# A change to a kernel

A Trainium2 kernel in raw Bass. Each change is traced through the code before it is run; then its result is given, and at the end why.

## The inputs

From the reference program:

~~~python
kernel_name = 'mk_macaron_d1_jaxref_r4_6484c9'
~~~

The reference program's inputs, by name, type and shape:

~~~text
L0_attn_x: float32 [32, 512, 256]
L0_attn_W_in: float32 [256, 32]
L0_attn_b_in: float32 [32]
L0_attn_W_dt1: float32 [256, 64]
L0_attn_b_dt1: float32 [64]
L0_attn_W_dt2: float32 [64, 256]
L0_attn_b_dt2: float32 [256]
L0_attn_A: float32 [1, 1, 256, 16]
L0_attn_D: float32 [256]
L0_ffn_w_gate: float32 [704, 256]
L0_ffn_w_up: float32 [704, 256]
L0_ffn_w_down: float32 [256, 704]
~~~

## The kernel

This version passes the check below. Parts that the changes do not touch are left out, as marked.

~~~python
from contextlib import ExitStack
import concourse.bass as bass
from concourse import mybir
ALU = mybir.AluOpType
ACT = mybir.ActivationFunctionType
AX = mybir.AxisListType
F32 = mybir.dt.float32
F16 = mybir.dt.float16
BF16 = mybir.dt.bfloat16
I32 = mybir.dt.int32
P = 128
BLOCK = 16
LN_EPS = 1e-5
MIN_SCALE = 1e-12
EXP_MASK = 0x7F800000
# ... lines 16 to 29 stand in the diff
    pieces = []
    for word in ORDER.split():
        stage, piece = word.split(".")
# ... lines 33 to 38 left out
        self.sem, self.per_unit = sem, per_unit
    def at(self, unit, n):
        return unit * self.per_unit + n
def first(unit):
    return isinstance(unit, int) and unit == 0
def macaron_program(nc, x, W_in, b_in, W_dt1, b_dt1, W_dt2, b_dt2, A, D, w_gate, w_up, w_down, out):
    NSEQ, L, DM = x.shape
# ... lines 46 to 51 stand in the diff
    HB = F // BLOCK
    FC = -(-F // P)
    WR = 2 * HB
# ... lines 55 to 58 left out
    with ctx:
        def sb(name, shape, dt=F32):
            return ctx.enter_context(nc.sbuf_tensor(name, shape, dt))
        def psum(name, shape, dt=F32):
            return ctx.enter_context(nc.psum_tensor(name, shape, dt))
        def count(name, per_unit=0):
            return Count(ctx.enter_context(nc.semaphore(name)), per_unit)
# ... lines 66 to 73 stand in the diff
        minus_half = sb("minus_half", [P, T])
        wgu = sb("wgu", [P, G, 2, 2 * F], F16)
        wd = sb("wd", [P, 2, FC, DM], F16)
# ... lines 77 to 80 left out
        w_back = sb("w_back", [P, 3])
        A_sb = sb("A_sb", [P, G, N])
# ... lines 83 to 90 stand in the diff
        b_dt2_sb = sb("b_dt2_sb", [P, G])
        x_in = sb("x_in", [P, T, DM])
        x_a = sb("x_a", [P, T, DM])
        x_s = sb("x_s", [P, T, DM])
        x_c = sb("x_c", [P, T, DM])
# ... lines 96 to 105 left out
        recip = sb("recip", [P, T * HB])
        scale_hi = sb("scale_hi", [P, T * HB], BF16)
        scale_lo = sb("scale_lo", [P, T * HB], F16)
# ... lines 109 to 115 stand in the diff
        x_scale_hi = sb("x_scale_hi", [P, T * XB_], BF16)
        x_scale_lo = sb("x_scale_lo", [P, T * XB_], F16)
# ... lines 118 to 126 stand in the diff
        qhT = sb("qhT", [P, 2, 2 * FC, P], F16)
        gate = sb("gate", [P, F])
        hid = sb("hid", [P, T, F])
# ... lines 130 to 132 left out
        s_neg = sb("s_neg", [P, T])
        s_rstd = sb("s_rstd", [P, T])
# ... lines 135 to 149 stand in the diff
        pool_const = count("pool_const")
        dve_const = count("dve_const")
        w_step = count("w_step")
# ... lines 153 to 156 left out
        x_loaded = count("x_loaded", 16)
        stored = count("stored", 16)
# ... lines 159 to 167 stand in the diff
        tr_out = count("tr_out", 2 * T)
# ... lines 169 to 177 stand in the diff
        s_norm = count("s_norm", 2)
        s_xhat = count("s_xhat", T)
        s_start = count("s_start", 2)
        xT_ps = count("xT_ps", G)
# ... lines 182 to 199 stand in the diff
        units = []
        for m in range(2):
            for c in range(G):
                cuts = [(0, bank_rows * WR), (512, (NR - bank_rows) * WR)]
                dst = [wgu[:, c, :, m * F:m * F + bank_rows * WR], wgu[:, c, :, m * F + bank_rows * WR:(m + 1) * F]]
# ... lines 205 to 215 left out
        def _(sp):
            def bcast(v, n):
# ... lines 218 to 225 stand in the diff
            for gi in range(G):
                sp.dma_start(b_dt2_sb[:, gi:gi + 1], b_dt2[gi * P:(gi + 1) * P].rearrange("(p a) -> p a", a=1)
                             ).then_inc(consts_in.sem, 16)
            for m, w in enumerate((w_gate, w_up)):
                if m:
                    sp.wait_ge(w_lo.sem, w_lo.at(0, 2 * G * m))
                src = w.rearrange("(b i) k -> i b k", i=BLOCK)
# ... lines 233 to 255 left out
        def _(pool):
# ... lines 257 to 269 left out
            def norm(unit, var, neg, rstd, nmr, ln, done, xhat):
                pool.wait_ge(ln.sem, ln.at(unit, 10))
                if not first(unit):
                    pool.wait_ge(xhat.sem, xhat.at(unit - 1, T))
                g.tensor_tensor(rstd[:], var[:], minus_half[:], ALU.pow).then_inc(done.sem, 1)
                pool.wait_ge(done.sem, done.at(unit, 1))
                g.tensor_tensor(nmr[:], neg[:], rstd[:], ALU.mult).then_inc(done.sem, 1)
# ... lines 277 to 298 stand in the diff
                    pool.wait_ge(step.sem, step.at(q, at + i))
                    g.tensor_tensor(vals[:, cols], vals[:, cols], magics[:, cols], ALU.add).then_inc(done.sem, 1)
                for i, cols in enumerate(parts):
                    pool.wait_ge(done.sem, done.at(q, base + 1 + i))
                    g.tensor_tensor(grids[:, cols], vals[:, cols], magics[:, cols],
                                    ALU.subtract).then_inc(done.sem, 1)
            def body(it, pieces, pass_a, pass_c):
                unit = {"A": pass_a, "C": pass_c, "S": it - 1}
                for stage, step, k in pieces:
                    if step == "ln" and stage == "S":
                        norm(unit["S"], s_var, s_neg, s_rstd, s_nmr, s_ln, s_norm, s_xhat)
                    elif step == "ln":
# ... lines 311 to 324 stand in the diff
                body(it, order(True, True, True), it * 2 - 2, it * 2 - 1)
# ... lines 326 to 328 left out
        def _(dve):
            v = nc.vector
            def blocks(t, nb, inner):
                return t.rearrange("p (t i b) -> p t i b" if not inner else "p (t i b) -> p t b i", i=BLOCK, b=nb)
            def over_positions(t, nb, groups):
                r = t.rearrange("p (t b) -> p t b", b=nb).unsqueeze(2)
# ... lines 335 to 341 stand in the diff
                                    over_positions(recips[0:rows, part[0] * nb:part[1] * nb], nb, part[1] - part[0]),
                                    ALU.mult).then_inc(step.sem, 1)
# ... lines 344 to 347 left out
                for k, part in enumerate(parts):
                    dve.wait_ge(step.sem, base + 3 + k)
                    v.tensor_scalar(cols(magics, part), cols(magics, part), 1.0, MAGIC, ALU.max,
# ... lines 351 to 363 stand in the diff
                parts = [(0, groups // 2), (groups // 2, groups)]
# ... lines 365 to 367 left out
                v.tensor_reduce(amax[0:rows, 0:ns], src.rearrange("p (t b i) -> p (t b) i", i=BLOCK, b=nb), AX.X,
                                ALU.max, apply_absolute_value=True).then_inc(w_step.sem, 1)
                dve.wait_ge(w_step.sem, base + 1)
                v.tensor_scalar(scale[0:rows, 0:ns], amax[0:rows, 0:ns], 1.0 / 6.0, MIN_SCALE, ALU.mult,
                                ALU.max).then_inc(w_step.sem, 1)
                dve.wait_ge(w_step.sem, base + 2)
                v.reciprocal(recip[0:rows, 0:ns], scale[0:rows, 0:ns]).then_inc(w_step.sem, 1)
                v.tensor_reduce(w_max[0:rows, m:m + 1], scale[0:rows, 0:ns], AX.X, ALU.max).then_inc(w_step.sem, 1)
                dve.wait_ge(w_step.sem, base + 3)
# ... lines 377 to 396 stand in the diff
                v.tensor_scalar(w_exp[:, m:m + 1].bitcast(I32), w_top[:, m:m + 1].bitcast(I32), EXP_MASK, None,
                                ALU.bitwise_and).then_inc(w_step.sem, 1)
                dve.wait_ge(w_step.sem, base + 18)
                v.tensor_scalar(w_up_by[:, m:m + 1].bitcast(I32), w_exp[:, m:m + 1].bitcast(I32), -1.0,
                                (254 + S_UP) * ONE_EXP, ALU.mult, ALU.add).then_inc(w_step.sem, 1)
                back = 2.0 ** -S_UP * (2.0 ** -S_UP * 0.5 if m == 2 else 1.0 / X_UP)
# ... lines 403 to 447 left out
            def parts_of_x(q):
# ... lines 449 to 451 left out
                for k, (a, b) in enumerate(x_halves):
                    dve.wait_ge(grid_x.sem, grid_x.at(q, 3 + k))
                    for part, s in ((0, x_scale_hi), (1, x_scale_lo)):
# ... lines 455 to 467 stand in the diff
                s = slice(a * nb, b * nb)
                rows3 = lambda t: t[:, s].rearrange("p (t b) -> p t b", b=nb)
                for t in (a, a + 1):
                    dve.wait_ge(hid_ready.sem, hid_ready.at(q, t + 1))
# ... lines 472 to 500 stand in the diff
                nb = HB
# ... lines 502 to 564 stand in the diff
                dst = {"A": x_a, "C": x_out}
                seq = it - 1
                for stage, step, k in pieces:
# ... lines 568 to 571 left out
                    elif step == "ln":
# ... lines 573 to 585 stand in the diff
                        parts_of_x(q[stage])
# ... lines 587 to 600 stand in the diff
            with dve.Fori(2, NSEQ) as it:
                body(it, order(True, True, True), it * 2 - 2, it * 2 - 1)
# ... lines 603 to 605 left out
        def _(act):
# ... lines 607 to 623 left out
            def take_h(q, t):
# ... lines 625 to 629 left out
                for part in range(2):
                    act.wait_ge(tr_full.sem, tr_full.at(q, 2 * t + part + 1))
                    a.copy(qhT[:, t % 2, part * FC:(part + 1) * FC], tr_ps[:, 0:FC]).then_inc(tr_out.sem, 1)
            def silu(q, t):
# ... lines 634 to 652 stand in the diff
                    a.activation(soft[:, gi, :], soft[:, gi, :], ACT.Exp, scale=-1.0).then_inc(soft_step.sem, 1)
# ... lines 654 to 663 stand in the diff
                                 scale=A_sb[:, gi, n:n + 1]).then_inc(decay_ready.sem, 1)
            def body(it, pieces, pass_a, pass_c):
                q = {"A": pass_a, "C": pass_c}
                src = {"A": x_in, "C": x_c}
# ... lines 668 to 683 stand in the diff
                        silu(q[stage], k)
                    elif step == "ht":
# ... lines 686 to 693 left out
        def _(pe):
# ... lines 695 to 697 left out
            for u, (m, c, cuts, dst, k) in enumerate(units):
# ... lines 699 to 704 left out
                for r in range(groups):
                    col = r * rows if r < bank_rows or m == 2 else 512 + (r - bank_rows) * rows
                    last = te.transpose(gu_ps[0:k, col:col + rows],
# ... lines 708 to 714 stand in the diff
                    pe.wait_ge(tr_out.sem, tr_out.at(q, n))
                else:
# ... lines 717 to 723 stand in the diff
                    for part in range(2):
                        for c in range(G):
                            last = te.transpose(x_bank(pair)[:, 4 * t + 2 * part + c],
# ... lines 727 to 733 stand in the diff
                        last = te.transpose(tr_ps[:, c], qh[:, part, t, c * P:(c + 1) * P], ident16[:])
                    last.then_inc(tr_full.sem, 1)
# ... lines 736 to 747 left out
            def down(q, t):
# ... lines 749 to 754 left out
                for c in range(FC):
                    for hp, wp in PARTS:
                        begin, end = (c, hp, wp) == (0, 0, 0), (c, hp) == (FC - 1, 1)
                        last = te.matmul(dn_ps[:, 0:DM], qhT[:, t % 2, hp * FC + c], wd[:, wp, c, :],
                                         start=begin, stop=end)
                last.then_inc(dn_ready.sem, 1)
# ... lines 761 to 825 stand in the diff
                        gate_up(q[stage], k)
                    elif step == "ht":
# ... lines 828 to 854 left out
~~~

## The check

Each version is built for the chip and then run in the instruction-level simulator with its race detector on. The run must end, and the outputs must be finite and agree with the reference within bounds. A version can fail by a data race, a semaphore race, a deadlock, NaN or inf, wrong values, a read of memory that it has not written, or a refusal by the build. The simulator fills memory that was never written with NaN and refuses most reads of bytes that still belong to an earlier tile. The race detector takes semaphore waits and drains, with what follows from them, as order. Queue order serves between TensorE's matmuls and transposes, except in the row-tile case below; on another engine it does not order a compute instruction's write after an earlier compute instruction's read, whatever the distance. It also counts as data races, when nothing orders them, two engines on one PSUM bank and 32-partition quadrant, reads included; two matmuls from different row tiles of one tiling mode into one bank and quadrant; and two Pool instructions in which different Q7 cores both read or both write the same 16 partitions, the cores being counted from each operand's start partition. A wait on an engine's compute instruction covers its earlier compute instructions. Most reads of SBUF or PSUM bytes last written under another tensor's name are refused, padding included.

## Change 1, to the kernel above

~~~diff
--- before.py
+++ after.py
@@ -16,14 +16,16 @@
 ONE_EXP = 2.0 ** 23
 MAGIC = 1.5 * 2.0 ** 22
 TIE_DOWN = 1.0 - 2.0 ** -22
+BC_PARTS = 3
 X_UP = 2.0 ** 11
 S_UP = 11
 ORDER = """
-    S.ln A.ln S.proj A.qx S.dt A.qy A.tx0 A.tx1 A.gu0 S.n0 A.hid0 A.gu1 S.n1 A.hid1 A.gu2 A.qh0 S.n2 A.hid2 A.gu3
-    A.qp0 C.ln S.n3 A.hid3 A.ht0 A.ht1 A.dn0 A.qh1 S.n4 A.res0 A.dn1 C.qx S.n5 A.res1 A.qp1 C.qy C.tx0 C.tx1 C.gu0
-    A.ht2 S.n6 C.hid0 A.dn2 C.gu1 A.ht3 S.n7 A.res2 C.hid1 A.dn3 C.gu2 C.qh0 S.n8 C.hid2 C.gu3 A.res3 C.qp0 S.n9
-    C.ht0 C.hid3 C.dn0 C.ht1 C.qh1 S.n10 C.res0 C.dn1 S.n11 C.res1 C.qp1 C.ht2 S.n12 C.dn2 C.ht3 S.n13 C.res2 C.dn3
-    S.n14 C.res3 S.n15 S.n16
+    S.ln A.ln S.proj A.qx S.bc S.dt S.r0 A.qy A.tx0 A.tx1 A.gu0 S.g0 S.r1 A.hid0 A.gu1 S.g1 S.p0 S.r2 A.hid1 A.gu2
+    A.qh0 S.g2 S.p1 S.r3 A.hid2 A.gu3 A.qp0 C.ln S.g3 S.p2 S.r4 A.hid3 A.ht0 A.ht1 A.dn0 A.qh1 S.g4 S.p3 S.r5
+    A.res0 A.dn1 C.qx S.g5 S.p4 S.r6 A.res1 A.qp1 C.qy C.tx0 C.tx1 C.gu0 A.ht2 S.g6 S.p5 S.r7 A.dn2 A.ht3 C.hid0
+    C.gu1 S.g7 S.p6 S.r8 A.res2 C.hid1 A.dn3 C.gu2 C.qh0 S.g8 S.p7 S.r9 C.hid2 C.gu3 A.res3 C.qp0 S.g9 S.p8 S.r10
+    C.ht0 C.hid3 C.dn0 C.ht1 C.qh1 S.g10 S.p9 S.r11 C.res0 C.dn1 S.g11 S.p10 S.r12 C.res1 C.qp1 C.ht2 S.g12 S.p11
+    S.r13 C.dn2 C.ht3 S.g13 S.p12 S.r14 C.res2 C.dn3 S.g14 S.p13 S.r15 C.res3 S.g15 S.p14 S.p15 S.y
 """
 def order(has_a, has_s, has_c):
     has = {"A": has_a, "S": has_s, "C": has_c}
@@ -46,6 +48,7 @@
     F = w_gate.shape[0]
     N = A.shape[3]
     R = W_dt1.shape[1]
+    K3 = BC_PARTS * 2 * N
     T = L // P
     G = DM // P
     XB_ = DM // BLOCK
@@ -66,8 +69,8 @@
         gu_ps = psum("gu_ps", [P, 1536])
         tr_ps = psum("tr_ps", [P, 8, P], F16)
         dn_ps = psum("dn_ps", [P, 512])
-        w_ps = psum("w_ps", [P, G, L])
-        h_ps = psum("h_ps", [P, 2, DM])
+        y_ps = psum("y_ps", [P, G, L])
+        rep_ps = psum("rep_ps", [P, L])
         ident = sb("ident", [P, P])
         ident16 = sb("ident16", [P, P], F16)
         ones = sb("ones", [P, P])
@@ -83,8 +86,10 @@
         inv_A = sb("inv_A", [P, G, N])
         diag_A = sb("diag_A", [P, G, N, P])
         D_rep = sb("D_rep", [P, DM])
-        b_in_rep = sb("b_in_rep", [P, 2 * N])
-        W_in_sb = sb("W_in_sb", [P, G, 2 * N])
+        b_in3 = sb("b_in3", [K3, 1])
+        W_in3 = sb("W_in3", [P, G, K3])
+        is_row = sb("is_row", [K3, 2 * N])
+        pick_row = sb("pick_row", [K3, 2 * N, P], BF16)
         W_dt1_sb = sb("W_dt1_sb", [P, G, R])
         b_dt1_sb = sb("b_dt1_sb", [R, 1])
         W_dt2_sb = sb("W_dt2_sb", [R, DM])
@@ -109,7 +114,7 @@
         row_top = sb("row_top", [P, T])
         row_exp = sb("row_exp", [P, T])
         row_up = sb("row_up", [P, T])
-        row_back = sb("row_back", [P, T])
+        row_back = sb("row_back", [P, 2, T])
         x_amax = sb("x_amax", [P, T * XB_])
         x_scale = sb("x_scale", [P, T * XB_])
         x_recip = sb("x_recip", [P, T * XB_])
@@ -118,9 +123,9 @@
         x_val = sb("x_val", [P, T * DM])
         x_magic = sb("x_magic", [P, T * DM])
         x_grid = sb("x_grid", [P, T * DM], F16)
-        val = sb("val", [P, T * F])
-        magic = sb("magic", [P, T * F])
-        grid = sb("grid", [P, T * F], F16)
+        val = sb("val", [P, 2 * F])
+        magic = sb("magic", [P, 2 * F])
+        grid = sb("grid", [P, 2 * F], F16)
         qx = sb("qx", [P, 2, T, DM], F16)
         qh = sb("qh", [P, 2, T, FC * P], F16)
         qxT = sb("qxT", [P, T // 2, 8, P], F16)
@@ -135,15 +140,18 @@
         s_nmr = sb("s_nmr", [P, T])
         s_xh = sb("s_xh", [P, T, DM])
         xT = sb("xT", [P, G, L])
-        bc = sb("bc", [P, T, 2 * N])
+        bc = sb("bc", [K3, L])
+        bc_rest = sb("bc_rest", [2 * K3 // 3, L])
+        bc_parts = sb("bc_parts", [K3, L], BF16)
         rT = sb("rT", [R, L])
         soft = sb("soft", [P, G, L])
-        lin = sb("lin", [P, G, L])
         dt = sb("dt", [P, G, L])
-        bx = sb("bx", [P, 2, T, DM])
+        B_rep = sb("B_rep", [P, 2, L])
+        C_rep = sb("C_rep", [P, 2, L])
+        bx = sb("bx", [P, 2, G, L])
         decay = sb("decay", [P, 2, G, L])
-        drive = sb("drive", [P, G, L])
         state = sb("state", [P, 2, G, L])
+        c_state = sb("c_state", [P, 2, G, L])
         consts_in = count("consts_in")
         waited = count("waited")
         w_in = count("w_in")
@@ -159,9 +167,9 @@
         f_ln = count("f_ln", 10)
         f_norm = count("f_norm", 2)
         f_xhat = count("f_xhat", T)
-        qx_step = count("qx_step", 15)
+        qx_step = count("qx_step", 13)
         grid_x = count("grid_x", 4)
-        qx_ready = count("qx_ready", 2)
+        qx_ready = count("qx_ready", 4)
         tx_full = count("tx_full", 2)
         tx_out = count("tx_out", 2)
         tr_full = count("tr_full", 2 * T)
@@ -169,9 +177,9 @@
         gu_ready = count("gu_ready", T)
         silu_ready = count("silu_ready", T)
         hid_ready = count("hid_ready", T)
-        qh_step = count("qh_step", 2 * 20)
+        qh_step = count("qh_step", 2 * 18)
         grid_h = count("grid_h", 2 * T)
-        qh_ready = count("qh_ready", T)
+        qh_ready = count("qh_ready", 2 * T)
         dn_ready = count("dn_ready", T)
         ffn_done = count("ffn_done", T)
         s_ln = count("s_ln", 10)
@@ -182,18 +190,21 @@
         xT_ready = count("xT_ready", G)
         bc_ps = count("bc_ps", 1)
         bc_ready = count("bc_ready", 1)
+        bc_step = count("bc_step", 5)
         r_ps = count("r_ps", 1)
         r_ready = count("r_ready", 1)
         z_ps = count("z_ps", G)
         soft_step = count("soft_step", 4 * G)
         dt_ready = count("dt_ready", 2)
-        bx_ready = count("bx_ready", T * N)
-        w_ready = count("w_ready", G * N)
+        rep_full = count("rep_full", 2 * N)
+        rep_out = count("rep_out", 2 * N)
+        bx_ready = count("bx_ready", G * N)
         decay_ready = count("decay_ready", G * N)
         drive_ready = count("drive_ready", G * N)
         state_ready = count("state_ready", G * N)
-        h_ready = count("h_ready", T // 2 * N)
-        y_done = count("y_done", T * N)
+        c_state_ready = count("c_state_ready", G * N)
+        y_added = count("y_added", G * N)
+        y_done = count("y_done", G)
         mats = [(WR, NR, XB_), (WR, NR, XB_), (P, DM // P, HB)]
         bank_rows = 512 // WR
         W_STEPS = 20
@@ -218,8 +229,10 @@
                 return v.rearrange("(a d) -> a d", a=1).broadcast_to([P, n])
             sp.dma_start(A_sb[:], A.rearrange("a b (g p) n -> p (a b g) n", p=P)).then_inc(consts_in.sem, 16)
             sp.dma_start(D_rep[:], bcast(D, DM)).then_inc(consts_in.sem, 16)
-            sp.dma_start(b_in_rep[:], bcast(b_in, 2 * N)).then_inc(consts_in.sem, 16)
-            sp.dma_start(W_in_sb[:], W_in.rearrange("(g p) n -> p g n", p=P)).then_inc(consts_in.sem, 16)
+            for k in range(0, K3, 2 * N):
+                sp.dma_start(b_in3[k:k + 2 * N, :], b_in.rearrange("(p a) -> p a", a=1)).then_inc(consts_in.sem, 16)
+                sp.dma_start(W_in3[:, :, k:k + 2 * N], W_in.rearrange("(g p) n -> p g n", p=P)
+                             ).then_inc(consts_in.sem, 16)
             sp.dma_start(W_dt1_sb[:], W_dt1.rearrange("(g p) n -> p g n", p=P)).then_inc(consts_in.sem, 16)
             sp.dma_start(b_dt1_sb[:], b_dt1.rearrange("(p a) -> p a", a=1)).then_inc(consts_in.sem, 16)
             sp.dma_start(W_dt2_sb[:], W_dt2).then_inc(consts_in.sem, 16)
@@ -277,22 +290,20 @@
             def start(seq):
                 pool.wait_ge(s_xhat.sem, s_xhat.at(seq, T))
                 if not first(seq):
-                    pool.wait_ge(y_done.sem, y_done.at(seq - 1, T * N))
+                    pool.wait_ge(y_done.sem, y_done.at(seq - 1, G))
                 g.tensor_tensor(x_s[:], s_xh[:], D_rep[:].unsqueeze(1).broadcast_to([P, T, DM]),
                                 ALU.mult).then_inc(s_start.sem, 1)
                 pool.wait_ge(s_start.sem, s_start.at(seq, 1))
                 g.tensor_tensor(x_s[:], x_s[:], x_a[:], ALU.add).then_inc(s_start.sem, 1)
             def bx_step(seq, n):
-                if n == 0:
-                    pool.wait_ge(bc_ready.sem, bc_ready.at(seq, 1))
-                if n >= 2:
-                    pool.wait_ge(w_ready.sem, w_ready.at(seq, G * (n - 1)))
-                else:
-                    if not first(seq):
-                        pool.wait_ge(w_ready.sem, w_ready.at(seq - 1, G * (N - 1 + n)))
-                pool.sem_inc(waited.sem, 1)
-                for t in range(T):
-                    g.tensor_scalar(bx[:, n % 2, t, :], s_xh[:, t, :], bc[:, t, n:n + 1], 1.0, ALU.mult,
+                pool.wait_ge(rep_out.sem, rep_out.at(seq, 2 * n + 1))
+                for gi in range(G):
+                    if n >= 2:
+                        pool.wait_ge(state_ready.sem, state_ready.at(seq, G * (n - 2) + gi + 1))
+                    else:
+                        if not first(seq):
+                            pool.wait_ge(state_ready.sem, state_ready.at(seq - 1, G * (N - 2 + n) + gi + 1))
+                    g.tensor_tensor(bx[:, n % 2, gi, :], xT[:, gi, :], B_rep[:, n % 2, :],
                                     ALU.mult).then_inc(bx_ready.sem, 1)
             def round_to_grid(q, step, at, done, base, parts, vals, magics, grids):
                 for i, cols in enumerate(parts):
@@ -311,14 +322,14 @@
                         norm(unit[stage], f_var, f_neg, f_rstd, f_nmr, f_ln, f_norm, f_xhat)
                     elif step == "proj":
                         start(unit["S"])
-                    elif step == "n" and k < N:
+                    elif step == "r":
                         bx_step(unit["S"], k)
                     elif step == "qx":
                         halves = [slice(0, T // 2 * DM), slice(T // 2 * DM, T * DM)]
                         round_to_grid(unit[stage], qx_step, 12, grid_x, 0, halves, x_val, x_magic, x_grid)
                     elif step == "qh":
-                        tiles = [slice(t * F, (t + 1) * F) for t in (2 * k, 2 * k + 1)]
-                        round_to_grid(unit[stage], qh_step, 20 * k + 12, grid_h, 4 * k, tiles, val, magic, grid)
+                        tiles = [slice(t * F, (t + 1) * F) for t in range(2)]
+                        round_to_grid(unit[stage], qh_step, 18 * k + 12, grid_h, 4 * k, tiles, val, magic, grid)
             body(0, order(True, False, False), 0, None)
             body(1, order(True, True, False), 1, None)
             with pool.Fori(2, NSEQ) as it:
@@ -335,7 +346,7 @@
                 return r.broadcast_to([t.shape[0], groups, BLOCK, nb])
             def to_magic(step, rows, parts, nb, source, base, recips, vals, magics):
                 def cols(t, part):
-                    return t[0:rows, part[0] * nb * BLOCK:part[1] * nb * BLOCK]
+                    return t[0:rows, (part[0] - parts[0][0]) * nb * BLOCK:(part[1] - parts[0][0]) * nb * BLOCK]
                 dve.wait_ge(step.sem, base)
                 for k, part in enumerate(parts):
                     v.tensor_tensor(blocks(cols(vals, part), nb, False), source(part),
@@ -351,13 +362,20 @@
                                     ALU.mult).then_inc(step.sem, 1)
             dve.wait_ge(pool_const.sem, 6)
             v.tensor_copy(ident16[:], ident[:]).then_inc(dve_const.sem, 1)
-            dve.wait_ge(consts_in.sem, (7 + G) * 16)
+            v.tensor_tensor(is_row[:], ident[0:K3, 0:2 * N], ident[0:K3, 2 * N:4 * N], ALU.add).then_inc(dve_const.sem, 1)
+            dve.wait_ge(dve_const.sem, 2)
+            v.tensor_tensor(is_row[:], is_row[:], ident[0:K3, 4 * N:6 * N], ALU.add).then_inc(dve_const.sem, 1)
+            dve.wait_ge(dve_const.sem, 3)
+            v.tensor_copy(pick_row[:], is_row[:].unsqueeze(2).broadcast_to([K3, 2 * N, P])).then_inc(dve_const.sem, 1)
+            dve.wait_ge(consts_in.sem, (5 + 2 * BC_PARTS + G) * 16)
             v.reciprocal(inv_A[:], A_sb[:]).then_inc(dve_const.sem, 1)
-            dve.wait_ge(dve_const.sem, 2)
+            dve.wait_ge(dve_const.sem, 5)
             for gi in range(G):
                 for n in range(N):
                     v.tensor_scalar(diag_A[:, gi, n, :], ident[:], inv_A[:, gi, n:n + 1], None,
                                     ALU.mult).then_inc(dve_const.sem, 1)
+            w_val, w_magic = (t[:].rearrange("p a g l -> p (a g l)") for t in (state, decay))
+            w_grid = c_state[:].rearrange("p a g l -> p (a g l)").bitcast(F16)
             for m, (rows, groups, nb) in enumerate(mats):
                 base = W_STEPS * m
                 src = matrix(m)
@@ -377,20 +395,20 @@
                 v.tensor_scalar(recip[0:rows, 0:ns], recip[0:rows, 0:ns], TIE_DOWN, None,
                                 ALU.mult).then_inc(w_step.sem, 1)
                 to_magic(w_step, rows, parts, nb, lambda part: natural[:, part[0]:part[1]], base + 5, recip,
-                         val, magic)
+                         w_val, w_magic)
                 for k, (a, b) in enumerate(parts):
                     c = slice(a * nb * BLOCK, b * nb * BLOCK)
                     dve.wait_ge(w_step.sem, base + 10 + k)
-                    v.tensor_tensor(val[0:rows, c], val[0:rows, c], magic[0:rows, c], ALU.add).then_inc(w_step.sem, 1)
+                    v.tensor_tensor(w_val[0:rows, c], w_val[0:rows, c], w_magic[0:rows, c], ALU.add).then_inc(w_step.sem, 1)
                 for k, (a, b) in enumerate(parts):
                     c = slice(a * nb * BLOCK, b * nb * BLOCK)
                     dve.wait_ge(w_step.sem, base + 12 + k)
-                    v.tensor_tensor(grid[0:rows, c], val[0:rows, c], magic[0:rows, c],
+                    v.tensor_tensor(w_grid[0:rows, c], w_val[0:rows, c], w_magic[0:rows, c],
                                     ALU.subtract).then_inc(w_step.sem, 1)
                 dve.wait_ge(w_step.sem, base + 15)
                 for a, b in parts:
                     v.tensor_tensor(blocks(src[:, a * nb * BLOCK:b * nb * BLOCK], nb, False),
-                                    blocks(grid[0:rows, a * nb * BLOCK:b * nb * BLOCK], nb, False),
+                                    blocks(w_grid[0:rows, a * nb * BLOCK:b * nb * BLOCK], nb, False),
                                     over_positions(scale[0:rows, a * nb:b * nb], nb, b - a),
                                     ALU.mult).then_inc(w_step.sem, 1)
                 dve.wait_ge(w_all.sem, m + 1)
@@ -455,13 +473,13 @@
                         v.tensor_tensor(qx[:, part, a:b, :].rearrange("p t (i b) -> p t i b", b=nb),
                                         blocks(x_grid[:, a * nb * BLOCK:b * nb * BLOCK], nb, False),
                                         over_positions(s[:, a * nb:b * nb], nb, b - a),
-                                        ALU.mult).then_inc(qx_step.sem if part == 0 else qx_ready.sem, 1)
+                                        ALU.mult).then_inc(qx_ready.sem, 1)
             def hidden(q, t):
                 dve.wait_ge(silu_ready.sem, silu_ready.at(q, t + 1))
                 dve.wait_ge(gu_ready.sem, gu_ready.at(q, t + 1))
                 v.scalar_tensor_tensor(hid[:, t, :], gu_ps[:, F:2 * F], w_back[:, 1:2], gate[:], ALU.mult,
                                        ALU.mult).then_inc(hid_ready.sem, 1)
-            def magic_of_h(q, half):
+            def magic_of_h(q, half, back):
                 nb = HB
                 a, b = 2 * half, 2 * half + 2
                 parts = [(a, a + 1), (a + 1, b)]
@@ -472,29 +490,29 @@
                     v.tensor_reduce(amax[:, t * nb:(t + 1) * nb],
                                     hid[:, t, :].rearrange("p (i b) -> p b i", b=nb), AX.X, ALU.max,
                                     apply_absolute_value=True).then_inc(qh_step.sem, 1)
-                dve.wait_ge(qh_step.sem, qh_step.at(q, 20 * half + 2))
+                dve.wait_ge(qh_step.sem, qh_step.at(q, 18 * half + 2))
                 v.tensor_scalar(scale[:, s], amax[:, s], 1.0 / 6.0, MIN_SCALE, ALU.mult,
                                 ALU.max).then_inc(qh_step.sem, 1)
-                dve.wait_ge(qh_step.sem, qh_step.at(q, 20 * half + 3))
+                dve.wait_ge(qh_step.sem, qh_step.at(q, 18 * half + 3))
                 v.reciprocal(recip[:, s], scale[:, s]).then_inc(qh_step.sem, 1)
                 v.tensor_reduce(row_top[:, a:b], rows3(scale), AX.X, ALU.max).then_inc(qh_step.sem, 1)
-                dve.wait_ge(qh_step.sem, qh_step.at(q, 20 * half + 5))
+                dve.wait_ge(qh_step.sem, qh_step.at(q, 18 * half + 5))
                 v.tensor_scalar(row_exp[:, a:b].bitcast(I32), row_top[:, a:b].bitcast(I32), EXP_MASK, None,
                                 ALU.bitwise_and).then_inc(qh_step.sem, 1)
                 v.tensor_scalar(recip[:, s], recip[:, s], TIE_DOWN, None, ALU.mult).then_inc(qh_step.sem, 1)
                 to_magic(qh_step, P, parts, nb,
                          lambda part: hid[:, part[0]:part[1], :].rearrange("p t (i b) -> p t i b", b=nb),
-                         qh_step.at(q, 20 * half + 7), recip, val, magic)
+                         qh_step.at(q, 18 * half + 7), recip, val, magic)
                 v.tensor_scalar(row_up[:, a:b].bitcast(I32), row_exp[:, a:b].bitcast(I32), -1.0,
                                 (254 + S_UP) * ONE_EXP, ALU.mult, ALU.add).then_inc(qh_step.sem, 1)
-                v.tensor_scalar(row_back[:, a:b], row_exp[:, a:b], w_back[:, 2:3], None,
+                v.tensor_scalar(back[:, a:b], row_exp[:, a:b], w_back[:, 2:3], None,
                                 ALU.mult).then_inc(qh_step.sem, 1)
-                dve.wait_ge(qh_step.sem, qh_step.at(q, 20 * half + 14))
+                dve.wait_ge(qh_step.sem, qh_step.at(q, 18 * half + 14))
                 v.tensor_tensor(rows3(scale), rows3(scale), row_up[:, a:b].unsqueeze(2).broadcast_to([P, 2, nb]),
                                 ALU.mult).then_inc(qh_step.sem, 1)
-                dve.wait_ge(qh_step.sem, qh_step.at(q, 20 * half + 16))
+                dve.wait_ge(qh_step.sem, qh_step.at(q, 18 * half + 16))
                 v.tensor_copy(scale_hi[:, s], scale[:, s]).then_inc(qh_step.sem, 1)
-                dve.wait_ge(qh_step.sem, qh_step.at(q, 20 * half + 17))
+                dve.wait_ge(qh_step.sem, qh_step.at(q, 18 * half + 17))
                 v.tensor_tensor(scale_lo[:, s], scale[:, s], scale_hi[:, s],
                                 ALU.subtract).then_inc(qh_step.sem, 1)
             def parts_of_h(q, half):
@@ -502,63 +520,62 @@
                 if not first(q):
                     dve.wait_ge(tr_full.sem, tr_full.at(q - 1, 2 * T))
                 for k, t in enumerate((2 * half, 2 * half + 1)):
-                    dve.wait_ge(qh_step.sem, qh_step.at(q, 20 * half + 18))
+                    dve.wait_ge(qh_step.sem, qh_step.at(q, 18 * half + 18))
                     dve.wait_ge(grid_h.sem, grid_h.at(q, 4 * half + 3 + k))
                     for part, sc in ((0, scale_hi), (1, scale_lo)):
                         v.tensor_tensor(qh[:, part, t, 0:F].rearrange("p (i b) -> p i b", b=nb),
-                                        grid[:, t * F:(t + 1) * F].rearrange("p (i b) -> p i b", b=nb),
+                                        grid[:, k * F:(k + 1) * F].rearrange("p (i b) -> p i b", b=nb),
                                         sc[:, t * nb:(t + 1) * nb].unsqueeze(1).broadcast_to([P, BLOCK, nb]),
-                                        ALU.mult).then_inc(qh_step.sem if part == 0 else qh_ready.sem, 1)
-            def ffn_residual(q, t, src, dst):
+                                        ALU.mult).then_inc(qh_ready.sem, 1)
+            def ffn_residual(q, t, src, dst, back):
                 dve.wait_ge(dn_ready.sem, dn_ready.at(q, t + 1))
-                v.scalar_tensor_tensor(dst[:, t, :], dn_ps[:, 0:DM], row_back[:, t:t + 1], src[:, t, :],
+                v.scalar_tensor_tensor(dst[:, t, :], dn_ps[:, 0:DM], back[:, t:t + 1], src[:, t, :],
                                        ALU.mult, ALU.add).then_inc(ffn_done.sem, 1)
-            def take_bc(seq):
-                dve.wait_ge(bc_ps.sem, bc_ps.at(seq, 1))
+            def split_bc(seq):
+                dve.wait_ge(bc_ready.sem, bc_ready.at(seq, 1))
                 if not first(seq):
-                    dve.wait_ge(bx_ready.sem, bx_ready.at(seq - 1, T * N))
-                v.tensor_tensor(bc[:], h_ps[:].rearrange("p a d -> p (a d)")[:, 0:T * 2 * N].rearrange(
-                    "p (t n) -> p t n", t=T), b_in_rep[:].unsqueeze(1).broadcast_to([P, T, 2 * N]),
-                    ALU.add).then_inc(bc_ready.sem, 1)
+                    dve.wait_ge(rep_full.sem, rep_full.at(seq - 1, 2 * N))
+                v.tensor_copy(bc_parts[:], bc[:]).then_inc(bc_step.sem, 1)
+                dve.wait_ge(bc_step.sem, bc_step.at(seq, 1))
+                v.tensor_tensor(bc_rest[:], bc[0:4 * N, :], bc_parts[0:4 * N, :], ALU.subtract).then_inc(bc_step.sem, 1)
+                dve.wait_ge(bc_step.sem, bc_step.at(seq, 2))
+                v.tensor_copy(bc_parts[0:4 * N, :], bc_rest[:]).then_inc(bc_step.sem, 1)
+                dve.wait_ge(bc_step.sem, bc_step.at(seq, 3))
+                v.tensor_tensor(bc_rest[0:2 * N, :], bc_rest[0:2 * N, :], bc_parts[0:2 * N, :],
+                                ALU.subtract).then_inc(bc_step.sem, 1)
+                dve.wait_ge(bc_step.sem, bc_step.at(seq, 4))
+                v.tensor_copy(bc_parts[0:2 * N, :], bc_rest[0:2 * N, :]).then_inc(bc_step.sem, 1)
             def make_dt(seq):
                 dve.wait_ge(soft_step.sem, soft_step.at(seq, 4 * G))
-                if not first(seq):
-                    dve.wait_ge(decay_ready.sem, decay_ready.at(seq - 1, G * N))
-                v.tensor_tensor(dt[:], lin[:], soft[:], ALU.add).then_inc(dt_ready.sem, 1)
+                v.tensor_tensor(dt[:], dt[:], soft[:], ALU.add).then_inc(dt_ready.sem, 1)
                 dve.wait_ge(dt_ready.sem, dt_ready.at(seq, 1))
                 v.tensor_scalar(dt[:], dt[:], 1e-7, 1e6, ALU.max, ALU.min).then_inc(dt_ready.sem, 1)
-            def add_state(seq, n, t):
-                m = T * n + t
-                dve.wait_ge(h_ready.sem, h_ready.at(seq, m // 2 + 1))
-                if n == 0:
-                    dve.wait_ge(s_start.sem, s_start.at(seq, 2))
-                else:
-                    dve.wait_ge(y_done.sem, y_done.at(seq, m + 1 - T))
-                dst = x_c if n == N - 1 else x_s
-                v.scalar_tensor_tensor(dst[:, t, :], h_ps[:, m % 2, :], bc[:, t, N + n:N + n + 1], x_s[:, t, :],
-                                       ALU.mult, ALU.add).then_inc(y_done.sem, 1)
-            def drive_step(seq, n, gi):
-                m = G * n + gi
-                dve.wait_ge(w_ready.sem, w_ready.at(seq, m + 1))
-                dve.wait_ge(decay_ready.sem, decay_ready.at(seq, m + 1))
-                v.scalar_tensor_tensor(drive[:, gi, :], decay[:, n % 2, gi, :], -1.0, w_ps[:, gi, :], ALU.add,
-                                       ALU.mult).then_inc(drive_ready.sem, 1)
-            def scan(seq, n, gi):
-                m = G * n + gi
-                if n >= 2:
-                    dve.wait_ge(h_ready.sem, h_ready.at(seq, T // 2 * (n - 1)))
-                dve.wait_ge(drive_ready.sem, drive_ready.at(seq, m + 1))
-                v.tensor_tensor_scan(state[:, n % 2, gi, :], decay[:, n % 2, gi, :], drive[:, gi, :], 0.0,
-                                     ALU.mult, ALU.add).then_inc(state_ready.sem, 1)
-            def state_step(seq, n):
-                for gi in range(G):
-                    if n < N:
-                        drive_step(seq, n, gi)
-                    if n > 0:
-                        add_state(seq, n - 1, 2 * gi)
-                        add_state(seq, n - 1, 2 * gi + 1)
-                    if n < N:
-                        scan(seq, n, gi)
+            def states(seq, n):
+                for gi in range(G):
+                    m = G * n + gi
+                    dve.wait_ge(bx_ready.sem, bx_ready.at(seq, m + 1))
+                    dve.wait_ge(decay_ready.sem, decay_ready.at(seq, m + 1))
+                    v.scalar_tensor_tensor(bx[:, n % 2, gi, :], decay[:, n % 2, gi, :], -1.0, bx[:, n % 2, gi, :], ALU.add,
+                                           ALU.mult).then_inc(drive_ready.sem, 1)
+                for gi in range(G):
+                    m = G * n + gi
+                    dve.wait_ge(drive_ready.sem, drive_ready.at(seq, m + 1))
+                    v.tensor_tensor_scan(state[:, n % 2, gi, :], decay[:, n % 2, gi, :], bx[:, n % 2, gi, :], 0.0,
+                                         ALU.mult, ALU.add).then_inc(state_ready.sem, 1)
+            def times_c(seq, n):
+                dve.wait_ge(rep_out.sem, rep_out.at(seq, 2 * n + 2))
+                for gi in range(G):
+                    if n >= 2:
+                        dve.wait_ge(y_added.sem, y_added.at(seq, G * (n - 2) + gi + 1))
+                    dve.wait_ge(state_ready.sem, state_ready.at(seq, G * n + gi + 1))
+                    v.tensor_tensor(c_state[:, n % 2, gi, :], state[:, n % 2, gi, :], C_rep[:, n % 2, :],
+                                    ALU.mult).then_inc(c_state_ready.sem, 1)
+            def take_y(seq):
+                dve.wait_ge(y_added.sem, y_added.at(seq, G * N))
+                dve.wait_ge(s_start.sem, s_start.at(seq, 2))
+                for b in range(G):
+                    v.tensor_tensor(x_c[:, 2 * b:2 * b + 2, :], x_s[:, 2 * b:2 * b + 2, :],
+                                    y_ps[:, b, :].rearrange("p (t d) -> p t d", d=DM), ALU.add).then_inc(y_done.sem, 1)
             def body(it, pieces, pass_a, pass_c):
                 q = {"A": pass_a, "C": pass_c}
                 src = {"A": x_in, "C": x_c}
@@ -573,13 +590,18 @@
                         if stage == "A":
                             dve.wait_ge(x_loaded.sem, x_loaded.at(it, 16))
                         else:
-                            dve.wait_ge(y_done.sem, y_done.at(it - 2, T * N))
+                            dve.wait_ge(y_done.sem, y_done.at(it - 2, G))
                         stats(q[stage], src[stage], f_stats, f_mv, f_var, f_neg, f_ln, f_norm)
                     elif step == "dt":
-                        take_bc(seq)
                         make_dt(seq)
-                    elif step == "n":
-                        state_step(seq, k)
+                    elif step == "bc":
+                        split_bc(seq)
+                    elif step == "g":
+                        states(seq, k)
+                    elif step == "p":
+                        times_c(seq, k)
+                    elif step == "y":
+                        take_y(seq)
                     elif step == "qx":
                         magic_of_x(q[stage])
                     elif step == "qy":
@@ -587,14 +609,14 @@
                     elif step == "hid":
                         hidden(q[stage], k)
                     elif step == "qh":
-                        magic_of_h(q[stage], k)
+                        magic_of_h(q[stage], k, row_back[:, "AC".index(stage)])
                     elif step == "qp":
                         parts_of_h(q[stage], k)
                     elif step == "res":
                         if stage == "C" and k == 0:
                             if not first(it - 2):
                                 dve.wait_ge(stored.sem, stored.at(it - 2 - 1, 16))
-                        ffn_residual(q[stage], k, src[stage], dst[stage])
+                        ffn_residual(q[stage], k, src[stage], dst[stage], row_back[:, "AC".index(stage)])
             body(0, order(True, False, False), 0, None)
             body(1, order(True, True, False), 1, None)
             dve.wait_ge(ffn_done.sem, ffn_done.at(1, T))
@@ -634,19 +656,25 @@
                 act.wait_ge(gu_ready.sem, gu_ready.at(q, t + 1))
                 a.activation(gate[:], gu_ps[:, 0:F], ACT.Silu, scale=w_back[:, 0:1]).then_inc(silu_ready.sem, 1)
             def project(seq):
+                if not first(seq):
+                    act.wait_ge(bx_ready.sem, bx_ready.at(seq - 1, G * N))
                 for gi in range(G):
                     act.wait_ge(xT_ps.sem, xT_ps.at(seq, gi + 1))
-                    a.copy(xT[:, gi, :], w_ps[:, gi, :]).then_inc(xT_ready.sem, 1)
+                    a.copy(xT[:, gi, :], y_ps[:, gi, :]).then_inc(xT_ready.sem, 1)
                 act.wait_ge(r_ps.sem, r_ps.at(seq, 1))
-                a.activation(rT[:], w_ps[0:R, 0, :], ACT.Identity, bias=b_dt1_sb[:]).then_inc(r_ready.sem, 1)
+                a.activation(rT[:], y_ps[0:R, 0, :], ACT.Identity, bias=b_dt1_sb[:]).then_inc(r_ready.sem, 1)
+                act.wait_ge(bc_ps.sem, bc_ps.at(seq, 1))
+                a.activation(bc[:], rep_ps[0:K3, :], ACT.Identity, bias=b_in3[:]).then_inc(bc_ready.sem, 1)
                 if not first(seq):
                     act.wait_ge(dt_ready.sem, dt_ready.at(seq - 1, 2))
                 for gi in range(G):
                     act.wait_ge(z_ps.sem, z_ps.at(seq, gi + 1))
-                    a.activation(soft[:, gi, :], w_ps[:, gi, :], ACT.Abs,
+                    a.activation(soft[:, gi, :], y_ps[:, gi, :], ACT.Abs,
                                  bias=b_dt2_sb[:, gi:gi + 1]).then_inc(soft_step.sem, 1)
-                for gi in range(G):
-                    a.activation(lin[:, gi, :], w_ps[:, gi, :], ACT.Relu,
+                if not first(seq):
+                    act.wait_ge(decay_ready.sem, decay_ready.at(seq - 1, G * N))
+                for gi in range(G):
+                    a.activation(dt[:, gi, :], y_ps[:, gi, :], ACT.Relu,
                                  bias=b_dt2_sb[:, gi:gi + 1]).then_inc(soft_step.sem, 1)
                 act.wait_ge(soft_step.sem, soft_step.at(seq, G))
                 for gi in range(G):
@@ -654,10 +682,25 @@
                 act.wait_ge(soft_step.sem, soft_step.at(seq, 3 * G))
                 for gi in range(G):
                     a.activation(soft[:, gi, :], soft[:, gi, :], ACT.Ln, bias=1.0).then_inc(soft_step.sem, 1)
-            def decay_step(seq, n):
+            def repeat_and_decay(seq, n):
                 if n == 0:
                     act.wait_ge(dt_ready.sem, dt_ready.at(seq, 2))
                 for gi in range(G):
+                    act.wait_ge(rep_full.sem, rep_full.at(seq, 2 * n + gi + 1))
+                    if gi == 0:
+                        if n >= 2:
+                            act.wait_ge(bx_ready.sem, bx_ready.at(seq, G * (n - 1)))
+                        else:
+                            if not first(seq):
+                                act.wait_ge(bx_ready.sem, bx_ready.at(seq - 1, G * (N - 1 + n)))
+                        a.copy(B_rep[:, n % 2, :], rep_ps[:]).then_inc(rep_out.sem, 1)
+                    else:
+                        if n >= 2:
+                            act.wait_ge(c_state_ready.sem, c_state_ready.at(seq, G * (n - 1)))
+                        else:
+                            if not first(seq):
+                                act.wait_ge(c_state_ready.sem, c_state_ready.at(seq - 1, G * (N - 1 + n)))
+                        a.copy(C_rep[:, n % 2, :], rep_ps[:]).then_inc(rep_out.sem, 1)
                     if n >= 2:
                         act.wait_ge(state_ready.sem, state_ready.at(seq, G * (n - 2) + gi + 1))
                     a.activation(decay[:, n % 2, gi, :], dt[:, gi, :], ACT.Exp,
@@ -668,16 +711,17 @@
                 for stage, step, k in pieces:
                     if step == "ln" and stage == "S":
                         if not first(it - 1):
-                            act.wait_ge(bx_ready.sem, bx_ready.at(it - 1 - 1, T * N))
+                            act.wait_ge(xT_ps.sem, xT_ps.at(it - 1 - 1, G))
+                            act.wait_ge(s_start.sem, s_start.at(it - 1 - 1, 1))
                         normalise(it - 1, x_a, s_rstd, s_nmr, s_xh, s_norm, s_xhat)
                     elif step == "ln":
                         if not first(q[stage]):
-                            act.wait_ge(qx_ready.sem, qx_ready.at(q[stage] - 1, 2))
+                            act.wait_ge(qx_ready.sem, qx_ready.at(q[stage] - 1, 4))
                         normalise(q[stage], src[stage], f_rstd, f_nmr, f_xh, f_norm, f_xhat)
                     elif step == "proj":
                         project(it - 1)
-                    elif step == "n" and k < N:
-                        decay_step(it - 1, k)
+                    elif step == "r":
+                        repeat_and_decay(it - 1, k)
                     elif step == "tx":
                         take_x(q[stage], k)
                     elif step == "gu":
@@ -708,7 +752,7 @@
                                         matrix(m)[:, r * width + c * P:r * width + c * P + k],
                                         ident[0:rows, 0:rows])
                 last.then_inc(w_tr.sem, 1)
-            pe.wait_ge(dve_const.sem, 2 + G * N)
+            pe.wait_ge(dve_const.sem, 5 + G * N)
             pe.wait_ge(w_lo.sem, w_lo.at(0, cuts_before))
             def tr_free(q, n):
                 if n:
@@ -717,7 +761,7 @@
                     if not first(q):
                         pe.wait_ge(tr_out.sem, tr_out.at(q - 1, tr_out.per_unit))
             def transpose_x(q, pair):
-                pe.wait_ge(qx_ready.sem, qx_ready.at(q, pair + 1))
+                pe.wait_ge(qx_ready.sem, qx_ready.at(q, 2 * pair + 2))
                 if not first(q):
                     pe.wait_ge(hid_ready.sem, hid_ready.at(q - 1, T))
                 for t in range(2):
@@ -727,7 +771,7 @@
                                                 qx[:, part, 2 * pair + t, c * P:(c + 1) * P], ident16[:])
                 last.then_inc(tx_full.sem, 1)
             def transpose_h(q, t):
-                pe.wait_ge(qh_ready.sem, qh_ready.at(q, t + 1))
+                pe.wait_ge(qh_ready.sem, qh_ready.at(q, 2 * t + 2))
                 for part in range(2):
                     tr_free(q, 2 * t + part)
                     for c in range(FC):
@@ -761,65 +805,53 @@
             def project(seq):
                 pe.wait_ge(s_xhat.sem, s_xhat.at(seq, T))
                 if not first(seq):
-                    pe.wait_ge(drive_ready.sem, drive_ready.at(seq - 1, G * N))
+                    pe.wait_ge(y_done.sem, y_done.at(seq - 1, G))
                 for gi in range(G):
                     for t in range(T):
-                        last = te.transpose(w_ps[:, gi, t * P:(t + 1) * P], s_xh[:, t, gi * P:(gi + 1) * P], ident[:])
+                        last = te.transpose(y_ps[:, gi, t * P:(t + 1) * P], s_xh[:, t, gi * P:(gi + 1) * P], ident[:])
                     last.then_inc(xT_ps.sem, 1)
                 pe.wait_ge(xT_ready.sem, xT_ready.at(seq, G))
-                if not first(seq):
-                    pe.wait_ge(y_done.sem, y_done.at(seq - 1, T * N))
-                h_flat = h_ps[:].rearrange("p a d -> p (a d)")
-                for t in range(T):
-                    for gi in range(G):
-                        last = te.matmul(h_flat[:, t * 2 * N:(t + 1) * 2 * N], xT[:, gi, t * P:(t + 1) * P],
-                                         W_in_sb[:, gi, :], start=gi == 0, stop=gi == G - 1)
-                last.then_inc(bc_ps.sem, 1)
-                for gi in range(G):
-                    last = te.matmul(w_ps[0:R, 0, :], W_dt1_sb[:, gi, :], xT[:, gi, :], start=gi == 0,
+                for gi in range(G):
+                    last = te.matmul(y_ps[0:R, 0, :], W_dt1_sb[:, gi, :], xT[:, gi, :], start=gi == 0,
                                      stop=gi == G - 1)
                 last.then_inc(r_ps.sem, 1)
+                if not first(seq):
+                    pe.wait_ge(rep_out.sem, rep_out.at(seq - 1, 2 * N))
+                for gi in range(G):
+                    last = te.matmul(rep_ps[0:K3, :], W_in3[:, gi, :], xT[:, gi, :], start=gi == 0, stop=gi == G - 1)
+                last.then_inc(bc_ps.sem, 1)
                 pe.wait_ge(r_ready.sem, r_ready.at(seq, 1))
                 for gi in range(G):
-                    te.matmul(w_ps[:, gi, :], W_dt2_sb[:, gi * P:(gi + 1) * P], rT[:], start=True,
+                    te.matmul(y_ps[:, gi, :], W_dt2_sb[:, gi * P:(gi + 1) * P], rT[:], start=True,
                               stop=True).then_inc(z_ps.sem, 1)
-            def to_channels(seq, n, gi):
-                if gi == 0:
-                    pe.wait_ge(bx_ready.sem, bx_ready.at(seq, T * (n + 1)))
-                if n:
-                    pe.wait_ge(drive_ready.sem, drive_ready.at(seq, G * (n - 1) + gi + 1))
-                else:
+            def repeat(seq, n):
+                for i in range(2):
+                    if n == 0 and i == 0:
+                        pe.wait_ge(bc_step.sem, bc_step.at(seq, 5))
+                    else:
+                        pe.wait_ge(rep_out.sem, rep_out.at(seq, 2 * n + i))
+                    te.matmul(rep_ps[:], pick_row[:, i * N + n, :], bc_parts[:], start=True,
+                              stop=True).then_inc(rep_full.sem, 1)
+            def add_y(seq, n):
+                if n == 0:
                     pe.wait_ge(soft_step.sem, soft_step.at(seq, 2 * G))
-                for t in range(T):
-                    last = te.transpose(w_ps[:, gi, t * P:(t + 1) * P], bx[:, n % 2, t, gi * P:(gi + 1) * P],
-                                        ident[:])
-                last.then_inc(w_ready.sem, 1)
-            def to_tokens(seq, n, pair):
-                if pair == 0:
-                    pe.wait_ge(state_ready.sem, state_ready.at(seq, G * (n + 1)))
-                if n == 0 and pair == 0:
-                    pe.wait_ge(bc_ready.sem, bc_ready.at(seq, 1))
-                else:
-                    pe.wait_ge(y_done.sem, y_done.at(seq, T * n + 2 * pair))
-                for t in range(2):
-                    for gi in range(G):
-                        col = (2 * pair + t) * P
-                        last = te.matmul(h_ps[:, t, gi * P:(gi + 1) * P], state[:, n % 2, gi, col:col + P],
-                                         diag_A[:, gi, n, :], start=True, stop=True)
-                last.then_inc(h_ready.sem, 1)
-            def state_step(seq, n):
-                for gi in range(G):
-                    if n < N:
-                        to_channels(seq, n, gi)
-                    if n > 0:
-                        to_tokens(seq, n - 1, gi)
+                for gi in range(G):
+                    pe.wait_ge(c_state_ready.sem, c_state_ready.at(seq, G * n + gi + 1))
+                    for t in range(T):
+                        col = t % 2 * DM + gi * P
+                        last = te.matmul(y_ps[:, t // 2, col:col + P], c_state[:, n % 2, gi, t * P:(t + 1) * P],
+                                         diag_A[:, gi, n, :], start=(n, gi, t % 2) == (0, 0, 0),
+                                         stop=(n, gi, t % 2) == (N - 1, G - 1, 1))
+                    last.then_inc(y_added.sem, 1)
             def body(it, pieces, pass_a, pass_c):
                 q = {"A": pass_a, "C": pass_c}
                 for stage, step, k in pieces:
                     if step == "proj":
                         project(it - 1)
-                    elif step == "n":
-                        state_step(it - 1, k)
+                    elif step == "r":
+                        repeat(it - 1, k)
+                    elif step == "p":
+                        add_y(it - 1, k)
                     elif step == "tx":
                         transpose_x(q[stage], k)
                     elif step == "gu":
~~~

### Trace

1. Hunks in order.
 - ORDER gains S.bc, S.r, S.g, S.p and S.y, and loses S.n. BC_PARTS=3 and K3 = 3·2N.
 - PSUM: `w_ps` and `h_ps` become `y_ps` and `rep_ps`.
 - SBUF: adds `b_in3`, `W_in3`, `is_row`, `pick_row`, `bc_rest`, `bc_parts`, `B_rep`, `C_rep`, `c_state`. `row_back` doubles, `val/magic/grid` halve to 2F, `bx` and `bc` change shape, `lin` and `drive` go.
 - Semaphores: qx_step 13, qx_ready 4, qh_step 36, qh_ready 2T; adds bc_step, rep_full, rep_out, c_state_ready, y_added; y_done is now G.
 - SP loads, Pool (start, bx, rounding slices), DVE (constants, weight preparation, quantising, split, states, times_c, take_y), ACT (project, repeat_and_decay) and PE (project, repeat, add_y) are rewritten.

2. Shapes. The slices imply T=4, L=512, DM=256, G=2, and ORDER implies N=16, so K3=96. PSUM: gu_ps has 3 banks, tr_ps 1, dn_ps 1, y_ps 2·2 KiB = 2, rep_ps 1. That makes 8, which fits exactly.

3. SBUF growth. Added: pick_row 8192, c_state 8192, B_rep and C_rep 8192, the bc family about 4600, W_in3 about 500. Removed: lin and drive 8192, and half of val/magic/grid, which is 20F bytes. The net is several KiB at most; the total cannot be formed from the printed lines.

4. Constants. SP now issues A, D, 3·2, W_dt1, b_dt1, W_dt2 and G more: 5+6+G, equal to `(5 + 2 * BC_PARTS + G) * 16`. dve_const runs ident16 1, is_row 2 and 3, pick_row 4, inv_A 5; PE waits `5 + G * N`. Each in-place step follows a wait on its predecessor. ACT reads b_in3 after bc_ps, and PE's wait on dve_const carries the DMA order to it.

5. Weight preparation in `state`, `decay`, `c_state`. The gate and up widths are NR·256, and w_down needs 2F. gu_ps has 1536 columns and holds 2F, so w_down fits in 2048. NR's definition is not printed as a whole, but if NR·WR=F with WR=F/8, then NR=8 and the width is exactly 2048. w_grid has 4096 fp16. The names stay those of the tensors. Are later writers ordered? ACT writes decay after dt_ready, a DVE instruction later than all of preparation. DVE's scan and times_c come after many DVE self-waits. Where `matrix` lives is left out.

6. bc split. W_in3 holds three copies, so rows 0-31, 32-63 and 64-95 of bc are equal. Step 1 writes bf16 parts to all; steps 2-3 replace rows 0-63 by the middle part, steps 4-5 rows 0-31 by the low part. Each step after the first has a wait on bc_step. is_row is 1 where k mod 32 = column, so `pick_row[:, i * N + n, :]` sums the three parts: the fp32 value comes back. The next sequence waits `rep_full.at(seq - 1, 2 * N)` before overwriting, and PE had seen bc_step 5.

7. Project. PE waits y_done(seq-1, 2), transposes into y_ps, waits xT_ready, then writes bank 0 (r). ACT reads it, and r_ready gates the z matmuls. rep_ps is written after rep_out(seq-1, 32). ACT overwrites xT after bx_ready(seq-1, 32), the last Pool reader. dt is overwritten by Relu after ACT's own decay_ready(seq-1, 32), and soft after dt_ready. soft_step counts 2 Abs, 2 Relu, 2 Exp, 2 Ln, and waits G, 3G and 4G match.

8. Repeat. n=0, i=0 waits bc_step 5, which follows ACT's read of rep_ps; i=1 waits rep_out 1; n=1 waits 2 and 3; n=15 waits 30 and 31. ACT overwrites B_rep slot n%2 after bx_ready G(n-1), which is Pool's step n-2, and C_rep after c_state_ready G(n-1). At n=0 of a later sequence the values are G·15 and at n=1 G·16, both correct. Pool reads xT after rep_out, a later ACT instruction than the xT copies.

9. States. Pool writes bx[n%2] after state_ready G(n-2)+gi+1, the scan that read it. drive in place waits bx_ready and decay_ready. Does the scan of n overwrite state before times_c(n-2) has read it on the same queue? The wait on drive_ready(m+1) is on an instruction issued after S.p(n-2), so it covers that read. c_state is reused after y_added G(n-2)+gi+1; across sequences, take_y waited y_added 32.

10. Accumulation. Bank t//2 holds columns t%2·256+gi·128. start is set at n=0, gi=0 for t=0 and t=2, the first matmul in each bank. As the Trainium skill's PSUM page states, this clears the whole bank's bits, so t=1, t=3 and gi=1 overwrite, then n≥1 adds. The earlier z data was read before, by soft_step 2G. No other start falls in those banks until y_done. The product is C·state/A, transposed to tokens, as before.

11. Removed waits. DVE's early wait on s_start 2 also protected x_a: A.res0 overwrites it while Pool `start` reads it. S.g0 precedes A.res0 and waits bx_ready, a later Pool instruction than both in `start`, so the read is covered. ACT overwrites s_xh after xT_ps and s_start 1, its two remaining readers. x_s is rewritten after y_done(seq-1, G). x_c is written at S.y, after C.res3 and the drive_ready waits of g15.

12. Halved val/grid. Per half: 7 steps, 6 in to_magic (8-13), then 14 row_up, 15 back, 16 scale, 17 hi, 18 lo. Pool waits 12 and 13, and parts_of_h waits 18. Half 1 overwrites val after qp0 waited grid_h 3 and 4, Pool's last reads. Pool overwrites grid after qh_step 18+12, issued after DVE's qp0 reads. ORDER keeps qp0 before qh1 and A.qp1 before C.qh0. `cols` subtracts parts[0][0], which suits half 1. The split row_back keeps A's and C's values apart.

13. qx. Pool's last wait, 13, equals the new per_unit; the body of magic_of_x is left out. transpose_x waits 2 and 4, ACT's reuse waits 4; qh_ready waits are 2t+2.

14. Deadlock. S.r(n) needs g(n-2) and p(n-2): r2 follows g1 and p0, r15 follows g14 and p13. p(n) follows g(n). C.hid0 precedes C.gu1, A.res2 precedes A.dn3, A.res3 precedes C.dn0, A.dn3 precedes C.ht0. PE's r(n), i=1 needs ACT's r(n) and older Pool steps. No cycle appears.

15. Operand rules. New DVE inputs all start at partition 0, Pool touches no PSUM, and each matmul has operands of one dtype with at most 512 columns. `bitcast(F16)` of an fp32 view changes element size on a contiguous row; alignment holds.

16. Weighing. No fault follows from the printed lines. The riskiest new access is DVE's write of x_a without the early s_start wait, closed by `dve.wait_ge(bx_ready.sem, bx_ready.at(seq, m + 1))`. Residual risk lies in left-out lines (`matrix`, magic_of_x) and the size-changing bitcast. The forecast is a pass.

Verdict before the run: it passes the check (chance of passing: 85 in 100).

### Result

The version passed the check.

## Why change 1 passed

A near version failed with a data race:

~~~text
RaceCondition: Single-core race (core 0)
WRITE(drive) without proper synchronization with prior op READ(drive) which is DVE instruction #237, but this WRITE is only synchronized with DVE instructions through #236.
Prior Instruction I-1199 : DVE TensorScalarPtr wait:S[drive_ready]>=1 out=[dt.float32@state_set:[[2048, 128], [1, 512]]] in=[dt.float32@decay_set:[[2048, 128], [1, 512]], 0, dt.float32@drive_set:[[1024, 128], [1, 512]]] op0=AluOpType.mult reverse0=False op1=AluOpType.add reverse1=False apply_transpose=False is_tensor_scalar_addr=False is_scalar_tensor_tensor=True is_tensor_tensor_scan=True negate_second_output=False  update:S[state_ready]++1
[cut]
~~~

From that version to this one (the hunks that bear on the fault; one other is left out):

~~~diff
--- before.py
+++ after.py
@@ -151,5 +151,4 @@
         bx = sb("bx", [P, 2, G, L])
         decay = sb("decay", [P, 2, G, L])
-        drive = sb("drive", [P, G, L])
         state = sb("state", [P, 2, G, L])
         c_state = sb("c_state", [P, 2, G, L])
@@ -301,8 +300,8 @@
                 for gi in range(G):
                     if n >= 2:
-                        pool.wait_ge(drive_ready.sem, drive_ready.at(seq, G * (n - 2) + gi + 1))
+                        pool.wait_ge(state_ready.sem, state_ready.at(seq, G * (n - 2) + gi + 1))
                     else:
                         if not first(seq):
-                            pool.wait_ge(drive_ready.sem, drive_ready.at(seq - 1, G * (N - 2 + n) + gi + 1))
+                            pool.wait_ge(state_ready.sem, state_ready.at(seq - 1, G * (N - 2 + n) + gi + 1))
                     g.tensor_tensor(bx[:, n % 2, gi, :], xT[:, gi, :], B_rep[:, n % 2, :],
                                     ALU.mult).then_inc(bx_ready.sem, 1)
@@ -557,10 +556,10 @@
                     dve.wait_ge(bx_ready.sem, bx_ready.at(seq, m + 1))
                     dve.wait_ge(decay_ready.sem, decay_ready.at(seq, m + 1))
-                    v.scalar_tensor_tensor(drive[:, gi, :], decay[:, n % 2, gi, :], -1.0, bx[:, n % 2, gi, :], ALU.add,
+                    v.scalar_tensor_tensor(bx[:, n % 2, gi, :], decay[:, n % 2, gi, :], -1.0, bx[:, n % 2, gi, :], ALU.add,
                                            ALU.mult).then_inc(drive_ready.sem, 1)
                 for gi in range(G):
                     m = G * n + gi
                     dve.wait_ge(drive_ready.sem, drive_ready.at(seq, m + 1))
-                    v.tensor_tensor_scan(state[:, n % 2, gi, :], decay[:, n % 2, gi, :], drive[:, gi, :], 0.0,
+                    v.tensor_tensor_scan(state[:, n % 2, gi, :], decay[:, n % 2, gi, :], bx[:, n % 2, gi, :], 0.0,
                                          ALU.mult, ALU.add).then_inc(state_ready.sem, 1)
             def times_c(seq, n):
~~~

The tightest place is the scratch that `states` fills with the drive term. In the near version it was one buffer, `drive`, reused at every n. The message names a scan that waits on `S[drive_ready]>=1`, which is n=0, gi=0, as DVE #237. The write that races with it is likely the one for n=1, gi=0. That write waits only for `bx_ready` and `decay_ready` at 3. In the first sequence, neither producer had waited for a scan before reaching those values. DVE's latest wait on itself, before the scan for gi=1, was on drive_ready 2, which reaches #236.

This version puts the term in `bx[:, n % 2, gi, :]`, so n=1 uses the other slot. At n=2 Pool first runs `pool.wait_ge(state_ready.sem, state_ready.at(seq, G * (n - 2) + gi + 1))`. For gi=0 that is state_ready 1, the very scan that went uncovered before. DVE then waits for bx_ready 5, so its in-place write inherits the order. Across sequences the wait is for 29 or 30 at n=0, and for 31 or 32 at n=1. The rule comes from the check and the message: DVE queue order does not order a write after an earlier read.

On a chip. No chip run of this version is shown, and a pass in the simulator leaves that open.

The trace in hindsight. The forecast was right. Step 9 decided it: Pool refills a bx slot only after "the scan that read it", and the drive write waits on `bx_ready`. Recounted: K3=96, eight PSUM banks, 11+G constant loads, 18 qh steps per half, `r2` after `g1` and `p0`. Step 16 called the x_a write the riskiest; its closure holds, but the near run failed at the scratch of step 9. The pass settles for the checker the SBUF total open in step 3, the size-changing bitcast, and the left-out `matrix` and `magic_of_x`. Step 5's NR=8 was an assumption marked as such. The steps on `matrix` and step 13 rested partly on left-out lines.

To carry over. When a Vector-engine loop reuses a scratch buffer on each trip, find a wait that reaches the last instruction that read it, starting with the second trip of the first sequence. If the term is computed in place in another engine's buffer, check that this engine's refill waits for the final reader and not for the first.
